# A change to a kernel

A Trainium2 kernel in raw Bass. Each change is traced through the code before it is run; then its result is given, and at the end why.

## The inputs

The reference program's inputs, by name, type and shape:

~~~text
x: float32 [32, 56, 128]
ctx_1024: float32 [32, 1500, 128]
L0_attn_Wq: float32 [128, 128]
L0_attn_Wkv: float32 [64, 128]
L0_attn_Wproj: float32 [128, 128]
L0_xattn_Wqkv: float32 [384, 128]
L0_xattn_Wout: float32 [128, 128]
L0_xattn_b_out: float32 [128]
L0_xattn_Wgate: float32 [128, 128]
L0_xattn_b_gate: float32 [128]
L0_xattn_gamma: float32 [128]
L0_xattn_beta: float32 [128]
L0_ffn_w_router: float32 [128, 8]
L0_ffn_b_router: float32 [8]
L0_ffn_w1: float32 [8, 128, 512]
L0_ffn_b1: float32 [8, 512]
L0_ffn_w2: float32 [8, 512, 128]
L0_ffn_b2: float32 [8, 128]
~~~

## The kernel

This version passes the check below. Parts that the changes do not touch are left out, as marked.

~~~python
from contextlib import ExitStack
import numpy as np
import concourse.bass as bass
from concourse import mybir
F32 = mybir.dt.float32
F32R = mybir.dt.float32r
U32 = mybir.dt.uint32
BF16 = mybir.dt.bfloat16
I32 = mybir.dt.int32
ALU = mybir.AluOpType
ACT = mybir.ActivationFunctionType
AX = mybir.AxisListType
B, T, D = 32, 56, 128
S = 1500
NH, HD = 16, 8
NKV = 4
N = B * T
TP = 2 * T
NT = N // TP
# ... lines 20 to 23 left out
HQ = NH * T
NP = B // 2
HALF = HQ // 2
GH = 4
NG = NH // GH
# ... lines 29 to 31 left out
E, F, TOPK = 8, 512, 2
CAP = max(1, int(1.25 * N / E))
SLOTS = E * CAP
NQ = SLOTS // TP
# ... lines 36 to 41 stand in the diff
VW = HD + 1
VROW = NH * VW + 14
NGRP = 4
BARRED = 1024
# ... lines 46 to 52 left out
W_COLS = [("qk", D + NKV * HD), ("v", NKV * HD), ("proj", D), ("xq", D), ("xqp", D), ("xk", D),
          ("xv", D), ("out", D), ("gate", D), ("gamma", 1), ("beta", 1), ("b_out", D), ("b_gate", D),
          ("router", E), ("b_router", E)]
C_COLS = [("ident", 128), ("causal", T), ("mask8", NH // 2), ("mask16", NH), ("mask4", GH), ("cosq", T), ("sinq", T),
          ("cosa", HD), ("sina", HD), ("before", TP), ("ones", TP), ("iota", E), ("slot", E),
          ("edge", NQ + 1), ("within", TP), ("high", TOPK * NT), ("low", TOPK * NT)]
def columns(cols):
    at, out = 0, {}
# ... lines 61 to 65 left out
C_AT, C_N = columns(C_COLS)
def strided(ap, dims, off=0):
    return bass.AP(ap.tensor, ap.offset + off, [list(ap.ap[0])] + [list(d) for d in dims])
# ... lines 69 to 71 left out
class Own:
    def __init__(self, eng, sem):
        self.eng, self.sem, self.n = eng, sem, 0
    def mark(self, ins):
        ins.then_inc(self.sem, 1)
        self.n += 1
    def settle(self):
        self.eng.wait_ge(self.sem, self.n)
    def link(self, ins):
        self.mark(ins)
        self.settle()
# ... lines 83 to 85 left out
    def sb(self, name, shape, dt=F32):
        return self.ctx.enter_context(self.nc.sbuf_tensor(name, shape, dt))
    def sem(self, name):
        return self.ctx.enter_context(self.nc.semaphore(name))
def layernorm_dve(own, rows, src, dst, stats, mv, rstd, std_wanted, std_done, signal=None):
    for t in range(NT):
        own.mark(own.eng.bn_stats(stats[0:rows, t, :], src[0:rows, t, :]))
    own.settle()
    for t in range(NT):
        own.mark(own.eng.bn_aggr(mv[0:rows, t, :], stats[0:rows, t, :]))
    own.settle()
    own.eng.tensor_scalar(rstd[0:rows, 0, :], mv[0:rows, :, 1], EPS_LN, None, ALU.add).then_inc(std_wanted, 1)
    own.eng.wait_ge(std_done[0], std_done[1])
    own.link(own.eng.reciprocal(rstd[0:rows, 1, :], rstd[0:rows, 0, :]))
    for t in range(NT):
        ins = own.eng.tensor_scalar(dst[0:rows, t, :], src[0:rows, t, :], mv[0:rows, t, 0:1],
                                    rstd[0:rows, 1, t:t + 1], ALU.subtract, ALU.mult)
        if signal is None:
            own.mark(ins)
        else:
            ins.then_inc(signal, 1)
    if signal is None:
        own.settle()
# ... lines 109 to 112 left out
def variance(dve, at, n):
# ... lines 114 to 116 left out
    dve.tensor_tensor(d, stats[:, :, 1], stats[:, :, 4], ALU.subtract).then_inc(at["var_made"], 1)
    positive(dve, at["rstd_made"], RSTD_STEPS * n)
    dve.tensor_tensor(v, stats[:, :, 2], stats[:, :, 5], ALU.add).then_inc(at["var_made"], 1)
    dve.wait_ge(at["var_made"], done + 2)
    dve.scalar_tensor_tensor(out=d, in0=d, scalar=float(D // 4), in1=d, op0=ALU.mult, op1=ALU.mult)\
       .then_inc(at["var_made"], 1)
    dve.wait_ge(at["var_made"], done + 3)
    dve.scalar_tensor_tensor(out=v, in0=v, scalar=float(D * EPS_LN), in1=d, op0=ALU.add, op1=ALU.add)\
       .then_inc(at["var_made"], 1)
def inverse_deviation(pool, at, n):
    scaled, v, mean, rstd, shift = (at[m][:] for m in ("scaled", "square", "mean", "rstd", "shift"))
    share, minus_half = (at["whole"][:, m, :] for m in range(2))
    pool.wait_ge(at["var_made"], VAR_STEPS * (n + 1))
    steps = ((scaled, v, share, ALU.mult), (rstd, scaled, minus_half, ALU.pow),
             (mean, at["stats"][:, :, 1], at["stats"][:, :, 4], ALU.add),
             (mean, mean, minus_half, ALU.mult), (shift, mean, rstd, ALU.mult))
    for step, (out, in0, in1, op) in enumerate(steps):
# ... lines 134 to 144 left out
def self_attention(nc, psum, wt, ct, x1, xq_split, start, tables, ins):
# ... lines 146 to 148 left out
    C = lambda n: ct[:, C_AT[n][0]:C_AT[n][1]]
    ident = C("ident")
    NQK = D + NKV * HD
    NHK = NH + NKV
# ... lines 153 to 155 left out
    with ExitStack() as ctx:
        k = Core(nc, ctx)
        xT = k.sb("a_xT", [128, N])
        xr = k.sb("a_xr", [TP, NT, D])
# ... lines 160 to 167 left out
        qbd = k.sb("a_qbd", [128, 2, 2, NH // 2, T])
# ... lines 169 to 171 left out
        rden = k.sb("a_rden", [TP, 2, 2 * GH * NKV])
        y = k.sb("a_y", [TP, 2, GT, D])
        yT = k.sb("a_yT", [128, GN])
        res = k.sb("a_res", [TP, GT, D])
        xn = k.sb("a_xn", [TP, GT, D])
# ... lines 177 to 186 left out
        known = k.sb("a_known", [TP, 2, GT])
# ... lines 188 to 202 left out
        turned, y_made, yT_made, yT_out, pr_made = (k.sem("a_turned"), k.sem("a_y_made"), k.sem("a_yT_made"),
# ... lines 204 to 215 left out
        heads = lambda a, g: flat(a, g).rearrange("p (h d) -> p h d", d=HD)
        group = lambda g: slice(g * GN, (g + 1) * GN)
        @block.sync
        def _(sp):
# ... lines 220 to 226 left out
            for n in range(2):
                for r in range(NB):
                    piece = slice(PIECE * r, PIECE * (r + 1))
# ... lines 230 to 246 left out
        def _(pe):
# ... lines 248 to 309 left out
            def turn_out(g):
                pe.wait_ge(o_out, GT * (g + 1))
                pick = strided(ident, [[32, NKV], [1, VW]])
                for i in range(GT):
                    for l in range(GH):
                        at = (GH * (i % 2) + l) * LANE
                        mm = pe.matmul(psum[0:TP, 6 + i // 2, at:at + LANE], oAll[:, g % 2, l, i * TP:(i + 1) * TP],
                                       pick, start=True, stop=True)
                    if i % 2:
                        mm.then_inc(turned, 1)
# ... lines 320 to 393 left out
        def _(act):
# ... lines 395 to 413 left out
            def exponential(n):
# ... lines 415 to 417 left out
                act.activation(prob[:, n % 3, :].rearrange("p (a c) -> p a c", a=2),
                               psum[:, 2 * (n % 2):2 * (n % 2) + 2, 0:HALF], ACT.Exp,
                               scale=HD ** -0.5).then_inc(e_made, 1)
            def attended(m):
                act.wait_ge(o_made, m + 1)
                g, i = divmod(m, GT)
                if g >= 2 and i == 0:
                    act.wait_ge(turned, 2 * (g - 1))
# ... lines 426 to 457 left out
            act.copy(cr[:], ct[:, C_AT["ident"][0]:C_AT["causal"][1]]).then_inc(rounded, 1)
# ... lines 459 to 462 left out
            for n in range(25):
# ... lines 464 to 473 left out
                if n == 7:
                    act.copy(noder[:].rearrange("p (c h t) -> p c h t", c=BQ, h=NH),
                             strided(node32[:], [[T, BQ], [0, NH], [1, T]])).then_inc(table_made, 1)
# ... lines 477 to 489 left out
        def _(dve):
            own = Own(dve, own_v)
            own.link(dve.memset(vx[:], 0.0))
            dve.memset(vx[:, :, :, HD:HD + 1], 1.0).then_inc(vx_ready, 1)
# ... lines 494 to 501 left out
            def squares(g):
                dve.wait_ge(sq_out, g + 1)
                dve.tensor_reduce(nrm[:, 0, g, :], heads(sq, g), AX.X, ALU.add).then_inc(nrm_in, 1)
# ... lines 505 to 513 left out
            def unit(g):
                own.settle()
                dve.tensor_tensor(heads(t1, g % 2), heads(t1, g % 2), strided(nrm[:, 0, g, :], [[1, GT * NHK], [0, HD]]),
                                  ALU.mult).then_inc(qn_made, 1)
# ... lines 518 to 522 left out
            def normalise(g):
                for a in range(2):
                    dve.wait_ge(turned, 2 * g + a + 1)
# ... lines 526 to 534 left out
            def first_norm(g):
# ... lines 536 to 539 left out
                dve.tensor_tensor(res[:], psum[0:TP, 6, 0:GT * D].rearrange("p (t d) -> p t d", t=GT), xr[:, tiles, :],
                                  ALU.add).then_inc(res_made, 1)
# ... lines 542 to 551 left out
                for i in range(GT):
                    dve.tensor_scalar(x1[:, GT * g + i, :], res[:, i, :], mv[:, i, 0:1], dev[:, g % 2, i:i + 1],
                                      ALU.subtract, ALU.mult).then_inc(x1_made, 1)
            def rotate_queries(g):
                for m, (tab, bank) in enumerate((("cosq", 7), ("sinq", 6))):
# ... lines 557 to 559 left out
                    dve.tensor_tensor(q_ab[:, m, :].rearrange("p (b q) -> p b q", q=T),
                                      psum[:, bank, 0:GN].rearrange("p (b q) -> p b q", q=T),
                                      strided(C(tab), [[0, 2 * GT], [1, T]]), ALU.mult).then_inc(q_rot, 1)
# ... lines 563 to 565 left out
                dve.tensor_tensor(q_sum[:, g % 2, :], q_ab[:, 0, :], q_ab[:, 1, :], ALU.add).then_inc(q_summed, 1)
# ... lines 567 to 615 left out
        def _(pool):
            pool.memset(start["vx"][:], 1.0)
            for m, value in enumerate((1.0 / D, -0.5)):
                pool.memset(start["whole"][:, m, :], value).then_inc(whole_made, 1)
# ... lines 620 to 647 left out
            for n in range(NP):
# ... lines 649 to 654 left out
                pool.tensor_tensor(qbd[:, n % 2, :, :, :],
                                   strided(qT[:, g % 2, at:at + TP], [[T, 2], [0, NH // 2], [1, T]]),
                                   strided(C("mask8"), [[0, 2], [1, NH // 2], [0, T]]), ALU.mult).then_inc(spread, 1)
# ... lines 658 to 669 left out
def cross_attention(nc, psum, wt, ct, xq_split, tables, o_dram, start, ctx_in):
    hat_dram, node_dram = tables
    C = lambda n: ct[:, C_AT[n][0]:C_AT[n][1]]
    ident = C("ident")
    NVG = NH // VH
    OC = VH * T
    with ExitStack() as ctx:
# ... lines 677 to 736 left out
        def _(sp):
# ... lines 738 to 758 left out
            def stack_keys(i, n, g):
# ... lines 760 to 762 left out
                for row, part in ((0, khi), (1, khi), (2, klo)):
                    sp.dma_start(stack[32 * row:32 * row + 32, n % 2, g, :].bitcast(F32),
                                 part[32 * g:32 * g + 32, n % 2, :].bitcast(F32)).then_inc(stack_got[n % 2], 16)
# ... lines 766 to 794 left out
        def _(pe):
# ... lines 796 to 843 left out
            def vals(i, n, r):
                if r == 2:
                    pe.wait_ge(m_made, seq(i, n) + 1)
                elif not isinstance(i, int) or n + 1 < B:
                    pe.wait_ge(k_crossed, NB * (seq(i, n) + 1) + r + 1)
                elif r == 1:
                    pe.wait_ge(v_out, NB * seq(i, n) + 1)
                for c in range(PIECE):
                    at = (PIECE * r + c) * CH
                    mm = pe.matmul(psum[0:CH, BX, c * D:(c + 1) * D], xT[:, n % 2, at:at + CH], W("xv"),
# ... lines 854 to 865 left out
            def period(i, p):
                for c in range(NC):
# ... lines 868 to 879 left out
                    if c == 6 and live(i, p + 1):
                        pe.wait_ge(g_max, seq(i, p + 1) + 1)
                        pe.wait_ge(v_out, NB * seq(i, p + 1) + 2)
                        pe.transpose(psum[0:NMX, BX, 0:128], mx1[:], ident).then_inc(gT_made, 1)
# ... lines 884 to 892 left out
        def _(act):
# ... lines 894 to 906 left out
            def period(i, p):
                for c in range(NC):
# ... lines 909 to 915 left out
                    if c in VALUES_AT and live(i, p + 1):
# ... lines 917 to 920 left out
                        act.copy(vx[:, n % 2, PIECE * r:PIECE * (r + 1), 0:NH * VW]
                                 .rearrange("p c (h d) -> p c h d", h=NH)[:, :, :, 0:HD],
                                 psum[0:CH, BX, 0:512].rearrange("p (c h d) -> p c h d", c=PIECE, h=NH))\
# ... lines 924 to 940 left out
        def _(dve):
            partner = [f // HD * HD + (f % HD + HD // 2) % HD for f in range(32)]
            def reduce(i, n, j):
# ... lines 944 to 947 left out
                dve.tensor_reduce(mx[:, m, r:r + 1], psum[:, BK + (seq(0, n) * NU + j) % 2, 0:KB], AX.X, ALU.max)\
                   .then_inc(g_red, 1)
            def rotate(i, n, r):
# ... lines 951 to 953 left out
                dve.tensor_tensor(t[:, 0, :], psum[:, BX, 0:KB], rope[:, 0, :], ALU.mult).then_inc(k_rot, 1)
# ... lines 955 to 961 left out
            def negate(i, n):
                dve.wait_ge(gT_made, seq(i, n) + 1)
                positive(dve, m_got[(n - 1) % 2], 16 * QC * (pair(i, n - 1) + 1))
                dve.tensor_scalar(mneg[:], psum[0:NMX, BX, 0:128], -1.0, None, ALU.mult)\
                   .then_inc(m_made, 1)
            STATS_AT = (5, 6, 7, 9, 10, 11)
            def period(i, p):
                for c in range(NC):
# ... lines 970 to 975 left out
                    if c == 4 and live(i, p + 1):
                        dve.wait_ge(g_red, NU * (seq(i, p + 1) + 1))
                        dve.tensor_reduce(mx1[:], mx[:], AX.X, ALU.max).then_inc(g_max, 1)
# ... lines 979 to 987 left out
        def _(pool):
            mask4 = C("mask4")
            def spread_max(i, n):
                positive(pool, g_made, NU * (seq(i, n) - 1))
                at = seq(i, n) * T
                pool.tensor_tensor(qmax[:, n % 2, :, :], strided(qh[:, bass.ds(at, T)].bitcast(F32), [[0, NH], [1, T]]),
                                   strided(C("mask16"), [[1, NH], [0, T]]), ALU.mult).then_inc(qm_made, 1)
            def spread(i, n, j):
# ... lines 996 to 998 left out
                pool.tensor_tensor(qstack[0:96, n % 2, j, :, :].rearrange("p g (h q) -> p g h q", h=GH),
                                   strided(qs[:, n % 2, :, :], [[T, NG], [0, GH], [1, T]]),
                                   strided(mask4[0:96], [[0, NG], [1, GH], [0, T]]), ALU.mult).then_inc(qk_made, 1)
            def add_turned(i, n, r):
                t = kt[:, r, :, :]
                pool.wait_ge(k_crossed, NB * seq(i, n) + r + 1)
                pool.tensor_tensor(t[:, 1, :], t[:, 1, :], tab[:, 1, r * KB:(r + 1) * KB], ALU.mult)\
                    .then_inc(k_turned, 1)
                pool.wait_ge(k_turned, NB * seq(i, n) + r + 1)
                pool.tensor_tensor(t[:, 0, :], t[:, 0, :], t[:, 1, :], ALU.add).then_inc(k_sum, 1)
            def low_keys(i, n, r):
                cols = slice(r * KB, (r + 1) * KB)
                pool.wait_ge(k_hi, NB * seq(i, n) + r + 1)
                pool.tensor_tensor(klo[:, n % 2, cols], kt[:, r, 0, :], khi[:, n % 2, cols].bitcast(F32),
                                   ALU.subtract).then_inc(k_split, 1)
# ... lines 1014 to 1029 left out
                    add_turned(i, p + 2, 2)
                    low_keys(i, p + 2, 1)
                if live(i, p + 3):
                    spread_max(i, p + 3)
# ... lines 1034 to 1040 stand in the diff
    ident = C("ident")
    OC = VH * T
    SEG = N // 4
    with ExitStack() as ctx:
        k = Core(nc, ctx)
        o = k.sb("c_o", [128, NT, 2 * VH, TP])
        att = k.sb("c_att", [TP, NT, D])
        gated = k.sb("c_gated", [TP, NT, D])
# ... lines 1049 to 1055 stand in the diff
        rt = k.sb("c_rt", [TP, 8, NT, E])
        col = k.sb("c_col", [TP, 2, NT])
        top = k.sb("c_top", [TP, NT, 8])
        topi = k.sb("c_topi", [TP, NT, 8], U32)
        topf = k.sb("c_topf", [TP, NT, 8])
        rowf = k.sb("c_rowf", [TP, TOPK, NT])
        block_of = k.sb("c_block_of", [TP, TOPK * NT])
        within = k.sb("c_within", [TP, TOPK * NT])
        parts = k.sb("c_parts", [TP, TOPK * NT, 2 * NQ], BF16)
# ... lines 1065 to 1071 stand in the diff
        b1s = k.sb("c_b1", [128, E, FT])
        b2s = k.sb("c_b2", [128, E])
        hid = k.sb("c_hid", [128, 2, FT, CAP])
        xb = k.sb("c_xb", [TP, NQ, D])
        xbT = k.sb("c_xbT", [128, SLOTS])
        obT = k.sb("c_obT", [128, SLOTS])
        picked = o[0:TP].rearrange("p b c t -> p (b c t)")[:, 0:TOPK * NT * D]\
                        .rearrange("p (n t d) -> p n t d", n=TOPK, t=NT)
        y = att
        rest = TOPK * NT * D
# ... lines 1082 to 1087 stand in the diff
        own_v = k.sem("c_own_v")
        oT_made, att_out, aT_made, aT_out, w_made, a_out, cT_made, cT_out, g_made, g_out, sig_out = (
            k.sem("c_oT_made"), k.sem("c_att_out"), k.sem("c_aT_made"), k.sem("c_aT_out"), k.sem("c_w_made"),
            k.sem("c_a_out"), k.sem("c_cT_made"), k.sem("c_cT_out"), k.sem("c_g_made"), k.sem("c_g_out"),
# ... lines 1092 to 1097 left out
        cleared, zeroed, kept = k.sem("c_cleared"), k.sem("c_zeroed"), k.sem("c_kept")
        queued = [k.sem(f"c_queued_{n}") for n in range(NQ // 4)]
        bT_made, bT_out, h_made, h_out, z_made, z_out = (k.sem("c_bT_made"), k.sem("c_bT_out"), k.sem("c_h_made"),
                                                         k.sem("c_h_out"), k.sem("c_z_made"), k.sem("c_z_out"))
        zT_made, zT_out = k.sem("c_zT_made"), k.sem("c_zT_out")
        less_made = k.sem("c_less_made")
        placed, found_made, index_made, shifted = (k.sem("c_placed"), k.sem("c_found_made"), k.sem("c_index_made"),
# ... lines 1105 to 1107 left out
        weights_made, second_weighted = k.sem("c_weights_made"), k.sem("c_second_weighted")
        block = ctx.enter_context(nc.Block())
        @block.sync
        def _(sp):
# ... lines 1112 to 1115 left out
            for n in range(TOPK):
                sp.dma_start(made_rows[:, n], xb[:, 0:NT, :]).then_inc(zeroed, 16)
            sp.dma_start(w1s[:], w1).then_inc(got_f, 16)
            sp.dma_start(w2s[:], w2).then_inc(got_f, 16)
            sp.dma_start(b1s[:], b1).then_inc(got_f, 16)
# ... lines 1121 to 1127 stand in the diff
                    sp.dma_start(picked[:, c, 4 * n:4 * n + 4, :], made_rows[:, c, 4 * n:4 * n + 4, :])\
                      .then_inc(got[n], 16)
            out_rows = out.rearrange("(t p) d -> p t d", p=TP)
            for n in range(4):
                sp.wait_ge(fin, 4 * n + 4)
                sp.dma_start(out_rows[:, 4 * n:4 * n + 4, :], gated[:, 4 * n:4 * n + 4, :]).then_inc(stored, 16)
            sp.wait_ge(zeroed, 16 * TOPK)
            sp.wait_ge(stored, 64)
        @block.gpsimd
# ... lines 1137 to 1149 stand in the diff
                for j in range(2 * n, 2 * n + 2):
                    pool.indirect_dma_start(
# ... lines 1152 to 1157 stand in the diff
                pe.wait_ge(waited, t + 1)
                mm = pe.transpose(psum[:, bank + t // 4, (t % 4) * TP:(t % 4 + 1) * TP], src[:, t, :],
                                  ident[0:rows, 0:rows])
                if t % 4 == 3:
                    mm.then_inc(made, 1)
        def product(pe, made, ready, src, weights, bank):
            for t in range(NT):
                if t % 4 == 0:
                    pe.wait_ge(ready, t // 4 + 1)
                mm = pe.matmul(psum[0:TP, bank + t // 4, (t % 4) * D:(t % 4 + 1) * D], src[:, t * TP:(t + 1) * TP],
                               weights, start=True, stop=True)
                if t % 4 == 3:
                    mm.then_inc(made, 1)
        @block.tensor
        def _(pe):
# ... lines 1173 to 1184 stand in the diff
            product(pe, g_made, cT_out, cT, W("gate"), 0)
            pe.wait_ge(g_out, 4)
            for n in range(5):
                for t in range(4 * n, min(4 * n + 4, NT)):
                    pe.wait_ge(x2_made, t + 1)
                    mm = pe.transpose(psum[:, 4 + n, (t % 4) * TP:(t % 4 + 1) * TP], x2[:, t, :], ident[0:TP, 0:TP])
                    if t % 4 == 3:
                        mm.then_inc(x2T_made, 1)
                if n >= 1:
                    pe.wait_ge(x2T_out, n)
                    for t in range(4 * n - 4, 4 * n):
                        mm = pe.matmul(psum[0:TP, 0, t * E:(t + 1) * E], x2T[:, t * TP:(t + 1) * TP], W("router"),
                                       start=True, stop=True)
            mm.then_inc(l_made, 1)
            pe.wait_ge(sel_made, 1)
            pe.matmul(psum[0:TP, 1, 0:NT * E], C("before")[0:TP], rt[:, 2, :, :], start=True, stop=True)
# ... lines 1201 to 1206 stand in the diff
                               stop=(q == TOPK * NT - 1))
            mm.then_inc(found_made, 1)
            pe.wait_ge(got_f, 64)
            def turn_in(n):
                pe.wait_ge(queued[n], 64)
                positive(pe, bT_out, n)
                for i in range(4):
                    mm = pe.transpose(psum[:, 5, i * TP:(i + 1) * TP], xb[:, 4 * n + i, :], ident[0:TP, 0:TP])
                mm.then_inc(bT_made, 1)
            def hidden(e):
# ... lines 1217 to 1223 stand in the diff
                              start=True, stop=True).then_inc(h_made, 1)
            def outcome(e):
                positive(pe, z_out, e)
                for f in range(FT):
                    pe.wait_ge(h_out, FT * e + f + 1)
                    mm = pe.matmul(psum[:, 4, 0:CAP], w2s[:, e, f, :], hid[:, e % 2, f, :],
                                   start=(f == 0), stop=(f == FT - 1))
                mm.then_inc(z_made, 1)
            turned, brought = 0, 0
            for e in range(E + 1):
                if e < E:
                    while brought < GROUPS[e]:
                        turn_in(brought)
                        brought += 1
                    hidden(e)
# ... lines 1239 to 1260 stand in the diff
                for n in range(4):
                    act.wait_ge(made, n + 1)
                    act.copy(dst[:, n * SEG:(n + 1) * SEG], psum[:, 4 + n, 0:SEG]).then_inc(out_sem, 1)
# ... lines 1264 to 1267 left out
            act.activation(x2[:], x2[:], ACT.Sigmoid).then_inc(sig_out, 1)
# ... lines 1269 to 1272 left out
            act.activation(rt[:, 1, :, :], rt[:, 0, :, :], ACT.Exp).then_inc(e_out, 1)
            act.wait_ge(got_f, 64)
            brought = 0
            for e in range(E):
                while brought < GROUPS[e]:
# ... lines 1278 to 1280 left out
                for f in range(FT):
# ... lines 1282 to 1284 left out
                    act.activation(hid[:, e % 2, f, :], psum[:, f, 0:CAP], ACT.Gelu, bias=b1s[:, e, f:f + 1])\
                       .then_inc(h_out, 1)
            def finish(n):
                act.wait_ge(shifted, n + 1)
                for t in range(4 * n, 4 * n + 4):
                    act.activation(gated[:, t, :], y[:, t, :], ACT.Identity, bias=col[:, 0, t:t + 1],
                                   scale=rstd[:, 1, t:t + 1]).then_inc(fin, 1)
            def weighted(n):
                act.wait_ge(got[n], 16 * TOPK)
                for t in range(4 * n, 4 * n + 4):
                    act.activation(picked[:, 1, t, :], picked[:, 1, t, :], ACT.Copy, scale=wk[:, 1, t:t + 1])\
                       .then_inc(second_weighted, 1)
# ... lines 1297 to 1304 left out
                    finish(n - 1)
            finish(3)
        @block.vector
# ... lines 1308 to 1322 stand in the diff
            for n in range(4):
                dve.wait_ge(w_made, n + 1)
                dve.tensor_tensor(four(gated, n), bank4(n), strided(W("b_out")[0:TP], [[0, 4], [1, D]]),
                                  ALU.add).then_inc(a_out, 4)
            for n in range(4):
                dve.wait_ge(g_made, n + 1)
# ... lines 1329 to 1338 stand in the diff
            own.link(dve.tensor_reduce(col[:, 0, :], rt[:, 3, :, :], AX.X, ALU.max))
            spread = lambda n: strided(col[:, n, :], [[1, NT], [0, E]])
            dve.tensor_tensor(rt[:, 0, :, :], rt[:, 3, :, :], spread(0), ALU.subtract).then_inc(e_in, 1)
            dve.wait_ge(e_out, 1)
            own.link(dve.tensor_reduce(col[:, 0, :], rt[:, 1, :, :], AX.X, ALU.add))
            own.link(dve.reciprocal(col[:, 1, :], col[:, 0, :]))
            own.link(dve.tensor_tensor(rt[:, 1, :, :], rt[:, 1, :, :], spread(1), ALU.mult))
            for t in range(NT):
                own.mark(dve.max(top[:, t, :], rt[:, 1, t, :]))
            own.settle()
            for t in range(NT):
                own.mark(dve.max_index(topi[:, t, :], top[:, t, :], rt[:, 1, t, :]))
            own.settle()
            own.link(dve.tensor_copy(topf[:], topi[:]))
            iota = strided(C("iota")[0:TP], [[0, NT], [1, E]])
            for n in range(TOPK):
                own.mark(dve.tensor_tensor(rt[:, 6 + n, :, :], iota, strided(topf[:, :, n:n + 1], [[8, NT], [0, E]]),
                                           ALU.is_equal))
# ... lines 1357 to 1368 stand in the diff
                                       ALU.add))
            for n in range(TOPK):
                own.mark(dve.tensor_tensor(rt[:, 2 + n, :, :], rt[:, 0, :, :], rt[:, 6 + n, :, :], ALU.mult))
            own.settle()
# ... lines 1373 to 1388 stand in the diff
            dve.wait_ge(found_made, 1)
# ... lines 1390 to 1402 stand in the diff
                own.mark(dve.tensor_tensor(rt[:, 2 + n, :, :], rt[:, 4, :, :], rt[:, 6 + n, :, :], ALU.mult))
            own.settle()
            own.link(dve.tensor_reduce(wk[:], rt[:, 2:4, :, :], AX.X, ALU.add))
            own.link(dve.tensor_tensor(col[:, 0, :], wk[:, 0, :], wk[:, 1, :], ALU.add))
            own.link(dve.tensor_scalar(col[:, 1, :], col[:, 0, :], 1e-6, None, ALU.max))
            own.link(dve.reciprocal(col[:, 0, :], col[:, 1, :]))
            dve.tensor_tensor(wk[:], wk[:], strided(col[:, 0, :], [[0, TOPK], [1, NT]]), ALU.mult)\
               .then_inc(weights_made, 1)
            dve.wait_ge(weights_made, 1)
            def expert_out(e):
                dve.wait_ge(z_made, e + 1)
                dve.tensor_scalar(obT[:, e * CAP:(e + 1) * CAP], psum[:, 4, 0:CAP], b2s[:, e:e + 1], None,
                                  ALU.add).then_inc(z_out, 1)
            def rows_out(n):
                dve.wait_ge(zT_made, n + 1)
                dve.wait_ge(bT_made, (2 * n + 1) // 4 + 1)
                dve.tensor_copy(xb[:, 2 * n:2 * n + 2, :],
# ... lines 1420 to 1429 stand in the diff
                q = slice(4 * n, 4 * n + 4)
                dve.wait_ge(std_out, 2 + n)
                own.link(dve.reciprocal(rstd[:, 1, q], rstd[:, 0, q]))
                dve.scalar_tensor_tensor(out=col[:, 0, q], in0=mv[:, q, 0], scalar=-1.0, in1=rstd[:, 1, q],
                                         op0=ALU.mult, op1=ALU.mult).then_inc(shifted, 1)
# ... lines 1435 to 1446 stand in the diff
                for t in tiles:
                    own.mark(dve.bn_aggr(mv[:, t, :], stats[:, t, :]))
                own.settle()
                dve.tensor_scalar(rstd[:, 0, 4 * n:4 * n + 4], mv[:, 4 * n:4 * n + 4, 1], EPS_LN, None, ALU.add)\
                   .then_inc(std_in, 1)
                if n >= 1:
                    finish(n - 1)
            finish(3)
def decoder_layer(nc, x_rows, x_cols, ctx_in, wpack, cpack, rope, hats, nodes, w1, b1, w2, b2, out):
# ... lines 1456 to 1462 stand in the diff
        psum = ctx.enter_context(nc.psum_tensor("psum", [128, 8, 512], F32))
        wt = k.sb("wt", [128, W_N])
        ct = k.sb("ct", [128, C_N])
        x1 = k.sb("x1", [TP, NT, D])
        start = {"xin": k.sb("xin", [128, 2, NC, D]), "tab": k.sb("tab", [128, 2, S]),
                 "vx": k.sb("cross_vx", [CH, 2, NC, VROW]), "whole": k.sb("whole", [CH, 2, NC]),
                 "qh": k.sb("q_high", [128, N], F32R),
# ... lines 1470 to 1474 left out
        hat_dram = nc.dram_tensor("bias_hats", [1 + 2 * HAT, S], F32, kind="Internal").ap()
        self_attention(nc, psum, wt, ct, x1, xq_split, start, (hat_dram, node_dram),
                       (x_rows, x_cols, wpack, cpack, ctx_in, rope, hats, nodes))
        cross_attention(nc, psum, wt, ct, xq_split, (hat_dram, node_dram), o_dram, start, ctx_in)
        mix_and_experts(nc, psum, wt, ct, x1, o_dram, tokens, made, (w1, b1, w2, b2), out)
def resize_weights(n_in, n_out):
    step = n_in / n_out
    at = (np.arange(n_out) + 0.5) * step - 0.5
    w = np.maximum(0.0, 1.0 - np.abs(at[None, :] - np.arange(n_in)[:, None]) / max(step, 1.0))
    return w / w.sum(0, keepdims=True)
def rotary(positions, width):
    half = width // 2
    inv = (np.float32(1.0) / np.float32(10000.0) ** (np.arange(0, width, 2, dtype=np.float32) / np.float32(width)))
    ang = (np.arange(positions, dtype=np.float32)[:, None] * inv[None, :].astype(np.float32)).astype(np.float32)
# ... lines 1489 to 1495 left out
def constants():
# ... lines 1497 to 1500 left out
    p = np.arange(128)
    put("ident", np.eye(128))
    put("mask16", (p[:, None] // HD == np.arange(NH)[None, :]) * 1.0)
    put("mask8", (p[:, None] % 64 // HD == np.arange(NH // 2)[None, :]) * 1.0)
    put("mask4", ((p[:, None] % 32) // HD == np.arange(GH)[None, :]) * 1.0)
    cq, sq, _ = rotary(T, HD)
    put("cosq", cq[:, p % HD].T * HD ** -0.5)
    put("sinq", sq[:, p % HD].T * HD ** -0.5)
    t = np.arange(T)
# ... lines 1510 to 1512 left out
    put("cosa", cq[np.arange(TP) % T])
    put("sina", sq[np.arange(TP) % T])
    put("before", (np.arange(TP)[:, None] < np.arange(TP)[None, :]) * 1.0)
# ... lines 1516 to 1522 stand in the diff
    put("within", np.tile(np.arange(TP), (128, 1)))
    ck, sk, _ = rotary(S, HD)
    rope = np.stack([ck[:, p % HD].T, sk[:, p % HD].T], 1).astype(np.float32)
    pos = np.arange(BIAS_LEN, dtype=np.float32)
    dist = np.abs(pos[None, :] - pos[:, None])
    bias = np.exp(-dist * np.float32(0.1)) - dist * np.float32(0.05)
    whole = 2 * S // 4
    hat = np.rint(resize_weights(BIAS_LEN, S) * whole)
    base = (bias.astype(np.float64) @ resize_weights(BIAS_LEN, T)) / whole
# ... lines 1532 to 1535 left out
    for n in range(NC):
        cols = slice(n * CH, (n + 1) * CH)
        touched = np.nonzero(hat[:, cols].sum(1))[0]
        assert len(touched) <= HAT
        for r, j in enumerate(touched):
            for off, part in ((0, hi), (HAT, lo)):
                hats[1 + off + r, cols] = hat[j, cols]
                nodes[n // BQ, off + r, n % BQ, :] = part[j]
    return c, rope, hats, nodes.reshape(128, BQ * T)
def kernel(x, ctx_1024, L0_attn_Wq, L0_attn_Wkv, L0_attn_Wproj, L0_xattn_Wqkv, L0_xattn_Wout, L0_xattn_b_out,
           L0_xattn_Wgate, L0_xattn_b_gate, L0_xattn_gamma, L0_xattn_beta, L0_ffn_w_router, L0_ffn_b_router,
           L0_ffn_w1, L0_ffn_b1, L0_ffn_w2, L0_ffn_b2):
    import concourse.bacc as bacc
    from concourse.bass_utils import run_bass_kernel_spmd
    a = {n: np.asarray(v) for n, v in locals().items() if n[0] in "xcL" and not n.startswith("concourse")}
    x = a["x"].reshape(N, D)
    wqkv = a["L0_xattn_Wqkv"]
# ... lines 1553 to 1562 stand in the diff
    arrays = {
        "x_rows": x, "x_cols": x.T, "ctx_in": np.pad(a["ctx_1024"].reshape(B, NC, CH, D).transpose(0, 2, 1, 3), ((0, 0), (0, 128 - CH), (0, 0), (0, 0))), "wpack": wpack, "cpack": cpack, "rope": rope,
        "hats": hats, "nodes": nodes,
        "w1": a["L0_ffn_w1"].transpose(1, 0, 2),
        "b1": a["L0_ffn_b1"].reshape(E, FT, 128).transpose(2, 0, 1),
        "w2": a["L0_ffn_w2"].reshape(E, FT, 128, D).transpose(2, 0, 1, 3),
# ... lines 1569 to 1572 left out
    args = [nc.dram_tensor(n, v.shape, F32, kind="ExternalInput").ap() for n, v in arrays.items()]
    out = nc.dram_tensor("out", (N, D), F32, kind="ExternalOutput").ap()
    decoder_layer(nc, *args, out)
    r = run_bass_kernel_spmd(nc, [arrays], core_ids=[0])
    return r.results[0]["out"].reshape(B, T, D)
~~~

## The check

Each version is built for the chip and then run in the instruction-level simulator with its race detector on. The run must end, and the outputs must be finite and agree with the reference within bounds. A version can fail by a data race, a semaphore race, a deadlock, NaN or inf, wrong values, a read of memory that it has not written, or a refusal by the build. The simulator fills memory that was never written with NaN and refuses most reads of bytes that still belong to an earlier tile.

## Change 1, to the kernel above

~~~diff
--- before.py
+++ after.py
@@ -36,6 +36,7 @@
 FAR = 2 * SLOTS
 PART = 64
 NOWHERE = 4 * N
+WHOLE = 2.0 ** 23
 FT = F // 128
 EPS_LN = 1e-5
 EPS_NORM = 1e-6
@@ -1034,7 +1035,7 @@
             periods(pool, period)
 def mix_and_experts(nc, psum, wt, ct, x1, o_dram, tokens, made, ins, out):
     w1, b1, w2, b2 = ins
-    token_rows = tokens.rearrange("(t p) d -> p t d", p=TP)
+    token_rows = tokens.rearrange("(n t p) d -> p n t d", n=TOPK, p=TP)
     made_rows = made.rearrange("(n t p) d -> p n t d", n=TOPK, p=TP)
     W = lambda n: wt[:, W_AT[n][0]:W_AT[n][1]]
     C = lambda n: ct[:, C_AT[n][0]:C_AT[n][1]]
@@ -1049,7 +1050,7 @@
         x2 = k.sb("c_x2", [TP, NT, D])
         cT = k.sb("c_cT", [128, N])
         x2T = cT
-        rden = k.sb("c_rden", [TP, 2, NH])
+        rden = k.sb("c_rden", [TP, 2, 2 * NH])
         mv = k.sb("c_mv", [TP, NT, 2])
         stats = k.sb("c_stats", [TP, NT, 6])
         rstd = k.sb("c_rstd", [TP, 2, NT])
@@ -1065,7 +1066,6 @@
         hot = k.sb("c_hot", [TP, TOPK * NT, TP], BF16)
         found = k.sb("c_found", [TP, 6, NQ])
         back = k.sb("c_back", [TP, NQ], U32)
-        pick = k.sb("c_pick", [TP, NQ], U32)
         wk = k.sb("c_wk", [TP, TOPK, NT])
         w1s = k.sb("c_w1", [128, E, F])
         w2s = k.sb("c_w2", [128, E, FT, D])
@@ -1082,6 +1082,8 @@
         reached = o[0:TP].rearrange("p b c t -> p (b c t)")[:, rest:rest + TOPK * NT * (NQ + 1)]\
                          .rearrange("p (q j) -> p q j", j=NQ + 1)
         rest += TOPK * NT * (NQ + 1)
+        run = o[0:TP].rearrange("p b c t -> p (b c t)")[:, rest + TOPK * NT * NQ:rest + TOPK * NT * NQ + 2 * (8 + NT) * E]\
+                     .rearrange("p (n t e) -> p n t e", n=2, e=E)
         inside = o[0:TP].rearrange("p b c t -> p (b c t)")[:, rest:rest + TOPK * NT * NQ]\
                         .rearrange("p (q j) -> p q j", j=NQ)
         got_o, got_f = [k.sem(f"c_got_o_{n}") for n in range(4)], k.sem("c_got_f")
@@ -1121,7 +1123,8 @@
             sp.dma_start(b2s[:], b2).then_inc(got_f, 16)
             sp.wait_ge(x2_made, NT)
             for n in range(4):
-                sp.dma_start(token_rows[:, 4 * n:4 * n + 4, :], x2[:, 4 * n:4 * n + 4, :]).then_inc(kept, 16)
+                for c in range(TOPK):
+                    sp.dma_start(token_rows[:, c, 4 * n:4 * n + 4, :], x2[:, 4 * n:4 * n + 4, :]).then_inc(kept, 16)
             sp.wait_ge(placed, 16 * NQ)
             for n in range(4):
                 for c in range(TOPK):
@@ -1137,13 +1140,24 @@
         def _(pool):
             pool.wait_ge(cT_made, 4)
             pool.tensor_tensor(gated[:], gated[:], x1[:], ALU.subtract).then_inc(less_made, 1)
+            last = slice(NT - 4, NT)
+            pool.wait_ge(less_made, 1)
+            pool.tensor_tensor(x1[:, last, :], x1[:, last, :], x1[:, last, :], ALU.add).then_inc(less_made, 1)
+            pool.wait_ge(less_made, 2)
+            pool.wait_ge(sig_out, 1)
+            pool.tensor_tensor(gated[:, last, :], gated[:, last, :], x2[:, last, :], ALU.mult).then_inc(less_made, 1)
+            pool.wait_ge(less_made, 3)
+            pool.tensor_tensor(gated[:, last, :], gated[:, last, :], x1[:, last, :], ALU.add).then_inc(less_made, 1)
             pool.wait_ge(index_made, 1)
-            pool.wait_ge(kept, 64)
+            pool.tensor_tensor(parts[:, :, 0:NQ], inside, strided(C("high")[0:TP], [[1, TOPK * NT], [0, NQ]]),
+                               ALU.mult).then_inc(less_made, 1)
+            pool.wait_ge(index_made, 2)
+            pool.wait_ge(kept, 16 * 4 * TOPK)
             pool.wait_ge(zeroed, 16 * TOPK)
             for j in range(NQ):
                 pool.indirect_dma_start(
                     out=xb[:, j, :], out_offset=None, in_=tokens,
-                    in_offset=bass.IndirectOffsetOnAxis(ap=pick[:, j:j + 1], axis=0), bounds_check=N - 1,
+                    in_offset=bass.IndirectOffsetOnAxis(ap=back[:, j:j + 1], axis=0), bounds_check=TOPK * N - 1,
                     oob_is_err=False).then_inc(queued[j // 4], 16)
             for n in range(NQ // 2):
                 pool.wait_ge(zT_out, n + 1)
@@ -1152,6 +1166,10 @@
                         out=made, out_offset=bass.IndirectOffsetOnAxis(ap=back[:, j:j + 1], axis=0),
                         in_=xb[:, j, :], in_offset=None, bounds_check=TOPK * N - 1, oob_is_err=False)\
                         .then_inc(placed, 16)
+            for n in range(1, 4):
+                part = picked[:, 1, 4 * n:4 * n + 4, :]
+                pool.wait_ge(second_weighted, 4 * (n + 1))
+                pool.tensor_tensor(part, part, x2[:, 4 * n:4 * n + 4, :], ALU.add).then_inc(less_made, 1)
         GROUPS = [-(-(e + 1) * CAP // (4 * TP)) for e in range(E)]
         def turn(pe, made, waited, src, rows, bank):
             for t in range(NT):
@@ -1173,12 +1191,14 @@
             for t in range(NT):
                 if t % 4 == 0:
                     pe.wait_ge(got_o[t // 4], 16)
-                if t >= 2:
-                    pe.wait_ge(att_out, t - 1)
+                if t >= 8 and t % 2 == 0:
+                    pe.wait_ge(att_out, t - 6)
                 for l in range(2 * VH):
                     at = 128 * l - VW * (l % 2)
-                    mm = pe.transpose(psum[0:TP, t % 2, at:at + 128], o[:, t, l, :], ident)
-                mm.then_inc(oT_made, 1)
+                    mm = pe.transpose(psum[0:TP, t % 8, at:at + 128], o[:, t, l, :], ident)
+                if t % 2:
+                    mm.then_inc(oT_made, 1)
+            pe.wait_ge(att_out, NT)
             turn(pe, aT_made, att_out, att, TP, 4)
             product(pe, w_made, aT_out, cT, W("out"), 0)
             turn(pe, cT_made, a_out, gated, TP, 4)
@@ -1201,6 +1221,8 @@
             pe.matmul(psum[0:TP, 2, 0:NT * E], C("ones")[0:TP], rt[:, 2, :, :], start=True, stop=True)\
               .then_inc(p_made, 1)
             for q in range(TOPK * NT):
+                if q == 0:
+                    pe.wait_ge(less_made, 5)
                 if q % 8 == 0:
                     pe.wait_ge(hot_made, q // 8 + 1)
                 mm = pe.matmul(psum[0:TP, 3, 0:2 * NQ], hot[:, q, :], parts[:, q, :], start=(q == 0),
@@ -1217,7 +1239,7 @@
                 pe.wait_ge(bT_out, GROUPS[e])
                 for f in range(FT):
                     if e == 0 and f == 3:
-                        pe.wait_ge(index_made, 1)
+                        pe.wait_ge(index_made, 2)
                     if e >= 1:
                         pe.wait_ge(h_out, FT * (e - 1) + f + 1)
                     pe.matmul(psum[:, f, 0:CAP], w1s[:, e, f * 128:(f + 1) * 128], xbT[:, e * CAP:(e + 1) * CAP],
@@ -1239,22 +1261,22 @@
                     if e + 1 < E and brought < GROUPS[e + 1]:
                         turn_in(brought)
                         brought += 1
-                if e >= 1:
+                if e >= 1 and e < E:
                     outcome(e - 1)
-                whole = e - 1 if e < E else E
-                if e == E:
-                    pe.wait_ge(z_out, E)
-                elif whole > 0:
-                    pe.wait_ge(z_out, whole)
-                while whole > 0 and turned < NQ and (turned + 2) * TP <= whole * CAP:
-                    n = turned // 2
-                    if n >= 2:
-                        pe.wait_ge(zT_out, n - 1)
-                    for j in range(2):
-                        mm = pe.transpose(psum[0:TP, 6 + n % 2, j * D:(j + 1) * D],
-                                          obT[:, (turned + j) * TP:(turned + j + 1) * TP], ident)
-                    mm.then_inc(zT_made, 1)
-                    turned += 2
+                for whole in ((e - 1,) if e < E else (E - 1, E)):
+                    if whole == E:
+                        outcome(E - 1)
+                    if whole > 0:
+                        pe.wait_ge(z_out, whole)
+                    while whole > 0 and turned < NQ and (turned + 2) * TP <= whole * CAP:
+                        n = turned // 2
+                        if n >= 2:
+                            pe.wait_ge(zT_out, n - 1)
+                        for j in range(2):
+                            mm = pe.transpose(psum[0:TP, 6 + n % 2, j * D:(j + 1) * D],
+                                              obT[:, (turned + j) * TP:(turned + j + 1) * TP], ident)
+                        mm.then_inc(zT_made, 1)
+                        turned += 2
         @block.scalar
         def _(act):
             def evacuate(made, out_sem, dst):
@@ -1308,15 +1330,13 @@
         def _(dve):
             own = Own(dve, own_v)
             dve.memset(xb[:], 0.0).then_inc(cleared, 1)
-            for t in range(NT):
-                dve.wait_ge(oT_made, t + 1)
-                p = psum[0:TP, t % 2, :]
-                own.link(dve.reciprocal(strided(rden[:, t % 2, :], [[4, 4], [1, 4]]),
-                                        strided(p, [[32, 4], [128, 4]], HD)))
-                dve.tensor_tensor(strided(att[:, t, :], [[4 * HD, 4], [HD, 4], [1, HD]]),
-                                  strided(p, [[32, 4], [128, 4], [1, HD]]),
-                                  strided(rden[:, t % 2, :], [[4, 4], [1, 4], [0, HD]]), ALU.mult)\
-                   .then_inc(att_out, 1)
+            for g in range(NT // 2):
+                dve.wait_ge(oT_made, g + 1)
+                p, over = psum[0:TP, 2 * (g % 4), :], rden[:, g % 2, :]
+                own.link(dve.reciprocal(strided(over, [[8, 4], [1, 8]]), strided(p, [[32, 4], [128, 8]], HD)))
+                dve.tensor_tensor(strided(att[:, 2 * g, :], [[HD, 4], [4 * HD, 8], [1, HD]]),
+                                  strided(p, [[32, 4], [128, 8], [1, HD]]),
+                                  strided(over, [[8, 4], [1, 8], [0, HD]]), ALU.mult).then_inc(att_out, 2)
             four = lambda a, n: a[:, 4 * n:4 * n + 4, :]
             rows = lambda name: strided(W(name)[0:TP], [[0, 4], [1, D]])
             bank4 = lambda n: psum[0:TP, n, 0:512].rearrange("p (t d) -> p t d", t=4)
@@ -1329,10 +1349,13 @@
                 dve.tensor_tensor(four(x2, n), bank4(n), rows("b_gate"), ALU.add).then_inc(g_out, 1)
             dve.wait_ge(sig_out, 1)
             dve.wait_ge(less_made, 1)
-            own.link(dve.tensor_tensor(gated[:], gated[:], x2[:], ALU.mult))
-            own.link(dve.scalar_tensor_tensor(out=gated[:], in0=x1[:], scalar=2.0, in1=gated[:],
-                                              op0=ALU.mult, op1=ALU.add))
+            most = slice(0, NT - 4)
+            own.link(dve.tensor_tensor(gated[:, most, :], gated[:, most, :], x2[:, most, :], ALU.mult))
+            own.link(dve.scalar_tensor_tensor(out=gated[:, most, :], in0=x1[:, most, :], scalar=2.0,
+                                              in1=gated[:, most, :], op0=ALU.mult, op1=ALU.add))
+            dve.wait_ge(less_made, 4)
             layernorm_dve(own, TP, gated, x2, stats, mv, rstd, std_in, (std_out, 1), x2_made)
+            own.mark(dve.memset(run, 0.0))
             dve.wait_ge(l_made, 1)
             own.link(dve.tensor_tensor(rt[:, 3, :, :], psum[0:TP, 0, 0:NT * E].rearrange("p (t e) -> p t e", e=E),
                                        strided(W("b_router")[0:TP], [[0, NT], [1, E]]), ALU.add))
@@ -1357,12 +1380,14 @@
             own.settle()
             dve.tensor_tensor(rt[:, 2, :, :], rt[:, 6, :, :], rt[:, 7, :, :], ALU.add).then_inc(sel_made, 1)
             dve.wait_ge(p_made, 1)
-            own.link(dve.memset(rt[:, 3, 0, :], 0.0))
-            own.link(dve.tensor_copy(rt[:, 4, :, :], psum[0:TP, 2, 0:NT * E].rearrange("p (t e) -> p t e", e=E)))
-            for t in range(1, NT):
-                own.link(dve.tensor_tensor(rt[:, 3, t, :], rt[:, 3, t - 1, :], rt[:, 4, t - 1, :], ALU.add))
+            own.link(dve.tensor_copy(run[:, 0, 9:8 + NT, :],
+                                     psum[0:TP, 2, 0:(NT - 1) * E].rearrange("p (t e) -> p t e", e=E)))
+            for n in range(4):
+                of = run[:, n % 2]
+                own.link(dve.tensor_tensor(run[:, 1 - n % 2, 8:, :], of[:, 8:, :], of[:, 8 - 2 ** n:8 + NT - 2 ** n, :],
+                                           ALU.add))
             own.link(dve.tensor_tensor(rt[:, 4, :, :], psum[0:TP, 1, 0:NT * E].rearrange("p (t e) -> p t e", e=E),
-                                       rt[:, 3, :, :], ALU.add))
+                                       run[:, 0, 8:, :], ALU.add))
             own.link(dve.tensor_scalar(rt[:, 0, :, :], rt[:, 4, :, :], float(CAP), float(FAR), ALU.is_ge, ALU.mult))
             own.link(dve.tensor_tensor(rt[:, 0, :, :], rt[:, 0, :, :], rt[:, 4, :, :], ALU.add))
             own.link(dve.tensor_tensor(rt[:, 0, :, :], rt[:, 0, :, :], strided(C("slot")[0:TP], [[0, NT], [1, E]]),
@@ -1373,16 +1398,17 @@
             own.link(dve.tensor_reduce(rowf[:], rt[:, 2:4, :, :], AX.X, ALU.add))
             Q = TOPK * NT
             slot = rowf[:].rearrange("p n t -> p (n t)")
+            own.link(dve.tensor_scalar(block_of[:], slot, 1.0 / TP, 0.5 - 0.5 / TP, ALU.mult, ALU.subtract))
+            own.link(dve.tensor_scalar(block_of[:], block_of[:], WHOLE, None, ALU.add))
+            own.link(dve.tensor_scalar(block_of[:], block_of[:], WHOLE, None, ALU.subtract))
+            own.link(dve.scalar_tensor_tensor(out=within[:], in0=block_of[:], scalar=-float(TP), in1=slot,
+                                              op0=ALU.mult, op1=ALU.add))
             own.link(dve.tensor_tensor(reached, strided(slot, [[1, Q], [0, NQ + 1]]),
                                        strided(C("edge")[0:TP], [[0, Q], [1, NQ + 1]]), ALU.is_ge))
-            own.mark(dve.tensor_reduce(block_of[:], reached[:, :, 1:NQ], AX.X, ALU.add))
-            own.link(dve.tensor_tensor(inside, reached[:, :, 0:NQ], reached[:, :, 1:NQ + 1], ALU.subtract))
-            own.mark(dve.scalar_tensor_tensor(out=within[:], in0=block_of[:], scalar=-float(TP), in1=slot,
-                                              op0=ALU.mult, op1=ALU.add))
-            for m, name in enumerate(("high", "low")):
-                own.mark(dve.tensor_tensor(parts[:, :, m * NQ:(m + 1) * NQ], inside,
-                                           strided(C(name)[0:TP], [[1, Q], [0, NQ]]), ALU.mult))
-            own.settle()
+            dve.tensor_tensor(inside, reached[:, :, 0:NQ], reached[:, :, 1:NQ + 1], ALU.subtract).then_inc(index_made, 1)
+            dve.wait_ge(index_made, 1)
+            own.link(dve.tensor_tensor(parts[:, :, NQ:2 * NQ], inside,
+                                       strided(C("low")[0:TP], [[1, Q], [0, NQ]]), ALU.mult))
             for q in range(0, Q, 8):
                 dve.tensor_tensor(hot[:, q:q + 8, :], strided(C("within")[0:TP], [[0, 8], [1, TP]]),
                                   strided(within[:, q:q + 8], [[1, 8], [0, TP]]), ALU.is_equal).then_inc(hot_made, 1)
@@ -1390,13 +1416,8 @@
             own.link(dve.tensor_copy(found[:, 0:2, :], psum[0:TP, 3, 0:2 * NQ].rearrange("p (m j) -> p m j", m=2)))
             own.link(dve.scalar_tensor_tensor(out=found[:, 2, :], in0=found[:, 0, :], scalar=float(PART),
                                               in1=found[:, 1, :], op0=ALU.mult, op1=ALU.add))
-            own.link(dve.tensor_scalar(found[:, 3, :], found[:, 2, :], 0.0, float(NOWHERE), ALU.is_equal, ALU.mult))
-            own.link(dve.scalar_tensor_tensor(out=found[:, 4, :], in0=found[:, 2, :], scalar=-1.0, in1=found[:, 3, :],
-                                              op0=ALU.add, op1=ALU.add))
-            own.link(dve.tensor_scalar(found[:, 5, :], found[:, 4, :], float(N), -float(N), ALU.is_ge, ALU.mult))
-            own.link(dve.tensor_tensor(found[:, 5, :], found[:, 5, :], found[:, 4, :], ALU.add))
-            own.link(dve.tensor_copy(back[:], found[:, 4, :]))
-            dve.tensor_copy(pick[:], found[:, 5, :]).then_inc(index_made, 1)
+            own.link(dve.tensor_scalar(found[:, 3, :], found[:, 2, :], -1.0, float(NOWHERE), ALU.mult, ALU.add))
+            dve.tensor_copy(back[:], found[:, 3, :]).then_inc(index_made, 1)
             own.link(dve.scalar_tensor_tensor(out=rt[:, 4, :, :], in0=rt[:, 4, :, :], scalar=float(CAP),
                                               in1=rt[:, 1, :, :], op0=ALU.is_lt, op1=ALU.mult))
             for n in range(TOPK):
@@ -1420,10 +1441,12 @@
                                 psum[0:TP, 6 + n % 2, 0:2 * D].rearrange("p (t d) -> p t d", t=2)).then_inc(zT_out, 1)
             done = 0
             for e in range(E):
-                expert_out(e)
+                if e < E - 1:
+                    expert_out(e)
                 while done < NQ // 2 and (done + 1) * 2 * TP <= e * CAP:
                     rows_out(done)
                     done += 1
+            expert_out(E - 1)
             for n in range(done, NQ // 2):
                 rows_out(n)
             def finish(n):
@@ -1435,12 +1458,16 @@
             for n in range(4):
                 tiles = range(4 * n, 4 * n + 4)
                 dve.wait_ge(got[n], 16 * TOPK)
+                if n >= 1:
+                    dve.wait_ge(less_made, 5 + n)
                 for t in tiles:
                     own.mark(dve.scalar_tensor_tensor(out=y[:, t, :], in0=picked[:, 0, t, :], scalar=wk[:, 0, t:t + 1],
-                                                      in1=x2[:, t, :], op0=ALU.mult, op1=ALU.add))
+                                                      in1=x2[:, t, :] if n == 0 else picked[:, 1, t, :],
+                                                      op0=ALU.mult, op1=ALU.add))
                 own.settle()
-                dve.wait_ge(second_weighted, 4 * (n + 1))
-                own.link(dve.tensor_tensor(four(y, n), four(y, n), picked[:, 1, 4 * n:4 * n + 4, :], ALU.add))
+                if n == 0:
+                    dve.wait_ge(second_weighted, 4)
+                    own.link(dve.tensor_tensor(four(y, 0), four(y, 0), picked[:, 1, 0:4, :], ALU.add))
                 for t in tiles:
                     own.mark(dve.bn_stats(stats[:, t, :], y[:, t, :]))
                 own.settle()
@@ -1456,7 +1483,7 @@
     xq_split = nc.dram_tensor("xq_split", [2, B, 32, NG, T], F32, kind="Internal").ap()
     node_dram = nc.dram_tensor("bias_nodes", [128, BQ * HQ], F32, kind="Internal").ap()
     o_dram = nc.dram_tensor("o_sums", [NT, 128, 2 * VH, 2, T], F32, kind="Internal").ap()
-    tokens = nc.dram_tensor("tokens", [N, D], F32, kind="Internal").ap()
+    tokens = nc.dram_tensor("tokens", [TOPK * N, D], F32, kind="Internal").ap()
     made = nc.dram_tensor("made", [TOPK * N, D], F32, kind="Internal").ap()
     with ExitStack() as ctx:
         k = Core(nc, ctx)
@@ -1516,7 +1543,7 @@
     put("ones", np.ones((TP, TP)))
     put("iota", np.tile(np.arange(E), (128, 1)))
     put("slot", np.tile(np.arange(E) * CAP, (128, 1)))
-    dest = 1 + np.arange(TP)[:, None] + TP * np.arange(TOPK * NT)[None, :]
+    dest = NOWHERE - (np.arange(TP)[:, None] + TP * np.arange(TOPK * NT)[None, :])
     put("high", dest // PART)
     put("low", dest % PART)
     put("edge", np.tile(TP * np.arange(NQ + 1), (128, 1)))
@@ -1553,10 +1580,11 @@
     partner = np.arange(D) // HD * HD + (np.arange(D) % HD + HD // 2) % HD
     wq, wk, wv = wqkv[:D], wqkv[D:2 * D], wqkv[2 * D:]
     lanes = np.arange(D).reshape(NKV, GH, HD).transpose(1, 0, 2).reshape(-1)
+    turned = np.arange(D).reshape(4, 4, HD).transpose(1, 0, 2).reshape(-1)
     rows = lambda v: np.broadcast_to(v[None, :], (128, v.shape[0]))
     wpack = np.concatenate(
         [a["L0_attn_Wq"].T[:, lanes], a["L0_attn_Wkv"].T, a["L0_attn_Wproj"].T[lanes], wq.T, wq[partner].T, wk.T,
-         wv.T, a["L0_xattn_Wout"].T, a["L0_xattn_Wgate"].T, a["L0_xattn_gamma"][:, None],
+         wv.T, a["L0_xattn_Wout"].T[turned], a["L0_xattn_Wgate"].T, a["L0_xattn_gamma"][:, None],
          a["L0_xattn_beta"][:, None], rows(a["L0_xattn_b_out"]), rows(a["L0_xattn_b_gate"]),
          a["L0_ffn_w_router"], rows(a["L0_ffn_b_router"])], axis=1)
     cpack, rope, hats, nodes = constants()
~~~

### Trace

1. The diff, hunk by hunk.
- New constant `WHOLE = 2.0 ** 23`.
- `token_rows` gains a copy axis, and `tokens` becomes `[TOPK * N, D]`. `rden` doubles and `pick` goes.
- `run` is a new view of `o`. The sync queue stores x2 twice into `tokens` (`kept`).
- Pool takes over the last four tiles of the gate mix, the high half of `parts`, gathers through `back`, and adds x2 into `picked[:, 1]` (`less_made` up to 8).
- PE turns `o` through eight banks and signals per pair. It waits `less_made` 5 and `index_made` 2, and its expert tail is reordered.
- DVE: paired reciprocal and multiply, split mix, doubling prefix sum in `run`, `block_of` by rounding, a shorter index path, a moved `expert_out(E - 1)`, and a new final sum.
- Host: `dest` is counted down from NOWHERE, and the rows of Wout.T are permuted by `turned`.

2. Sizes: N = 1792, TP = 112, NT = 16, CAP = 280, SLOTS = 2240, NQ = 20, FAR = 4480, NOWHERE = 7168. The new eight-part stride of 128 over two 512-word banks goes with four transposes per tile, so `2 * VH` is 4.

3. Attention turn. Does PE overwrite a bank still being read? At t = 8 it waits `att_out` ≥ 2, which is pair g = 0 (banks 0, 1). At t = 14 it waits 8, which is pair 3 (banks 6, 7). `oT_made` reaches 8, and DVE waits g + 1 up to 8. The Trainium skill's TensorE page says matmuls complete in program order, so the mark on the odd tile covers the even one. The later `turn` into banks 4 to 7 stands behind `att_out` ≥ 16 = 8 × 2. The orders hold.

4. Head order. `att` now puts old feature 32a + 8b + d at 32b + 8a + d. `turned` as `reshape(4, 4, HD).transpose(1, 0, 2)` picks exactly old row 32a + 8b + d for position 32b + 8a + d. The product with `W("out")` is unchanged. Reads reach 96 + 8 within each 128-column slot, clear of the unwritten tails.

5. Gate mix. Pool makes x1 = 2·x1 for tiles 12 to 15 (`less_made` 2), waits `sig_out`, multiplies (3) and adds (4). DVE handles tiles 0 to 11 after 1, and waits 4 before `layernorm_dve` writes x2. The slices are disjoint and each Pool step waits on the one before it. The formula (a − x1)·g + 2·x1 is kept.

6. `run`. `picked` covers words 0 to 4095, `reached` to 4767, `inside` to 5407 and `run` to 5791, out of 16·4·112 = 7168. Who writes the padding? `dve.memset(run, 0.0)` is marked and covered by the next `own.link`. The copy fills rows 9 to 23 with counts 0 to 14, and row 8 stays 0. Steps 1, 2, 4 and 8 read rows from 7, 6, 4 and 0. The last one, n = 3, writes `run[:, 0]`, which is read next. The exclusive prefix is right.

7. Block index. `block_of` = slot/112 − (0.5 − 0.5/112), then + 2^23, then − 2^23, each stored as fp32. For slot = 112b + r, the value before rounding is between b − 0.4955 and b + 0.4955. For b ≥ 1 the sum is at least 2^23, where fp32 spacing is 1, so the result is b. Example: slot 112 gives 0.5045, which rounds to 1. The top in-range slot, 2239, gives 19.4955, which rounds to 19.

8. Block 0: does the same spacing hold there? Slot 0 gives −0.4955, so the sum is 8388607.5045. This lies below 2^23, where fp32 spacing is 0.5. It is stored as 8388607.5, and subtracting 2^23 leaves −0.5, not 0. For slot 27, 27/112 − 0.4955 = −0.2545, which also becomes −0.5. For slot 28, −0.2455 becomes 0. So slots 0 to 27 get `block_of` = −0.5.

9. Effect. `within` = −112·(−0.5) + slot = slot + 56. Slots 0 to 27 then light `hot` columns 56 to 83. `inside` is still computed from the edges, so they remain in block 0. Expert 0's ranks 0 to 27 therefore land on the rows of slots 56 to 83. Does any line restore them? `hot` compares with this `within` directly and nothing later corrects it.

10. Carry on to `found`. Rows 0 to 27 of block 0 receive nothing: found = 0 and back = 7168, above the bound 3583, so no token is fetched or returned. Rows 56 to 83, where filled, receive two values: (7168 − d1) + (7168 − d2). Then back = d1 + d2 − 7168, at most 7165 − 7168, which is negative. Converted to U32, it can name neither intended row; the Trainium skill does not say how the conversion treats it. Up to 56 assignments of expert 0 lose their outputs, and `made` keeps the zeros stored earlier unless a stray write lands.

11. Remaining index path. `high` is at most 112 and `low` at most 63, both exact in BF16. Found = 7168 − d gives back = d, and the doubled `tokens` supplies row d for both choices. `kept` totals 16·8 = 128, matching `16 * 4 * TOPK`. DVE signals `inside` at `index_made` 1, Pool writes `parts[:, :, 0:NQ]` (`less_made` 5), DVE writes the other half, and PE waits 5 plus `hot_made`, whose DVE producers follow a settled low half.

12. Expert tail. At e = 8 PE first handles whole = 7: 16·112 = 1792 ≤ 1960, so `turned` reaches 16, needing `z_out` 7. DVE at e = 7 performs `rows_out` up to done = 8 before `expert_out(7)`. PE then issues `outcome(7)` and the last two pairs. No cycle forms.

13. Final sum. For n = 1, 2, 3 Pool waits `second_weighted` 8, 12, 16 and brings `less_made` to 6, 7, 8. DVE waits 5 + n. For n = 0 the old path remains, with its wait of 4. Every reader is ordered.

14. The synchronisation traced holds. The fault in step 8 is arithmetic and occurs whenever expert 0 receives tokens, on every schedule. The vacant `xb` rows are cleared and `made` is zeroed, so the missing contributions are finite. The likely first failure is token outputs that lack or misplace expert 0's share. What remains uncertain is how large the misrouted share is against the bounds, and how the negative conversion behaves.

Verdict before the run: it gives wrong values (chance of passing: 6 in 100).

### Result

The version failed with a data race.

~~~text
RaceCondition: Single-core race (core 0)
WRITE(made) without proper synchronization with prior op WRITE(made) that updates c_placed to 16, but this WRITE only waited on c_placed >= 0. Both are SDMA packets (numbered per (queue, engine) ring, over the whole run, in the order their producers registered them): prior is packets on SWDGE queue 0 (qPoolDynamic) engines 8,9,10,11 (#20 on engine 0); current is packet #37 on SWDGE queue 0 (qPoolDynamic) engine 8: one is a single packet on engine 8 and the other is sprayed over several engines, of which that one is not known to move, alone, the bytes both touch, so no ring position is credited [cut]
Prior Instruction I-6280 :  PL DMACopy out=[dt.float32@made_set:[[128, 3584], [1, 128]]] in=[dt.float32@c_xb_set:[[2560, 112], [1, 128]], dt.uint32@c_back_set:[[20, 112], [1, 1]], R[Pool_val_3583_6278]] queue=qPoolDynamic mode=Copy oob_is_err=False cce_op=AluOpType.bypass single_packet=False ant_dge_precooked=False  update:S[c_placed]+=16
Current Instruction I-6339 :  PL DMACopy out=[dt.float32@made_set:[[128, 3584], [1, 128]]] in=[dt.float32@c_xb_set+2176:[[2560, 112], [1, 128]], dt.uint32@c_back_set+17:[[20, 112], [1, 1]], R[Pool_val_3583_6337]] queue=qPoolDynamic mode=Copy oob_is_err=False cce_op=AluOpType.bypass single_packet=False ant_dge_precooked=False  update:S[c_placed]+=16
~~~

## Why change 1 failed

Another version passed the same check. Against the failing version:

~~~diff
--- before.py
+++ after.py
@@ -36,7 +36,7 @@
 FAR = 2 * SLOTS
 PART = 64
 NOWHERE = 4 * N
-WHOLE = 2.0 ** 23
+WHOLE = 1.5 * 2 ** 23
 FT = F // 128
 EPS_LN = 1e-5
 EPS_NORM = 1e-6
~~~

The rounding constant is at fault. For slots 0 to 27, slot/112 − (0.5 − 0.5/112) runs from −0.4955 to −0.2545. Adding `WHOLE = 2.0 ** 23` gives a sum below 2^23, where fp32 spacing is 0.5, so `block_of` becomes −0.5. `within` becomes slot + 56. `inside` comes from the edges and keeps these slots in block 0, so columns 56 to 83 of `hot` match two assignments each where slots 56 to 83 are also filled. `back` is then d1 + d2 − 7168, at most −3.

The U32 conversion likely clamps this to 0. A wrapped value would exceed `bounds_check` and be dropped. The scatter from `xb[:, 0, :]` (I-6280, `c_back_set`) then hits row 0 of `made`, and likely so does I-6339 (j = 17), row 0's rightful owner. The message names no row. The scatters wait only on `zT_out`, never on `placed`; distinct indices are their only protection, and the old exact count of `reached` gave that.

`WHOLE = 1.5 * 2 ** 23` keeps every sum where spacing is 1, which cures the fault. The rule is fp32 arithmetic on the printed code. A chip would be harmed: misrouted tokens follow from the arithmetic, and the Trainium skill's DMA page says nothing orders DMAs across engines (not run).

The trace in hindsight. Steps 8 to 10 reach the cause, and their numbers recount correctly: slots 0 to 27, the shift of 56, and d1 + d2 − 7168. The wrong step is 14, which turned this into missing expert outputs and forecast wrong values. Step 10 had left "unless a stray write lands" open and did not follow that branch.

The unchecked assumption was that a bad index only loses or misplaces data. The printed scatter, `out=made, out_offset=bass.IndirectOffsetOnAxis(ap=back[:, j:j + 1], axis=0)`, runs for pairs of blocks behind `pool.wait_ge(zT_out, n + 1)` with no wait on `placed`. A stray in-bounds row therefore collides with its owner's unordered write, and a race is met before any output is compared. Step 14's "The synchronisation traced holds" missed that this order rests on unique indices. How a negative value becomes U32 is not printed, so the clamp to 0 could only be posed as one of two branches. The trace named no second fault.

To carry over. When rounding by adding and subtracting a large constant, check the smallest, negative inputs against the fp32 spacing just below the power of two. If the result feeds the row indices of scatters that do not wait on each other, treat a repeated in-bounds index as a race as well as a wrong value.
